# A change to a kernel

A Trainium2 kernel in raw Bass. Each change is traced through the code before it is run; then its result is given, and at the end why.

## The inputs

From the reference program:

~~~python
kernel_name = 'mk_hybrid_d1_jaxref_r8_0b7c15'
~~~

The reference program's inputs, by name, type and shape:

~~~text
L0_attn_a_hidden_states: float32 [8, 512, 128]
L0_attn_a_Wq: float32 [128, 1024]
L0_attn_a_Wk: float32 [128, 1024]
L0_attn_a_Wv: float32 [128, 1024]
L0_attn_a_Wo: float32 [1024, 128]
L0_attn_a_rel_bias_table: float32 [32, 16]
L0_attn_b_Wq: float32 [128, 128]
L0_attn_b_bq: float32 [128]
L0_attn_b_Wk: float32 [128, 128]
L0_attn_b_bk: float32 [128]
L0_attn_b_Wv: float32 [128, 128]
L0_attn_b_bv: float32 [128]
L0_attn_b_dist_emb: float32 [255, 8]
L0_attn_b_Wo: float32 [128, 128]
L0_attn_b_bo: float32 [128]
L0_attn_b_ln_gamma: float32 [128]
L0_attn_b_ln_beta: float32 [128]
L0_ffn_wqkv: float32 [2, 128, 1536]
L0_ffn_q_scale: float32 [2, 64]
L0_ffn_k_scale: float32 [2, 64]
L0_ffn_wo: float32 [2, 512, 128]
L0_ffn_ln_g: float32 [2, 128]
L0_ffn_ln_b: float32 [2, 128]
L0_ffn_w1: float32 [2, 128, 682]
L0_ffn_b1: float32 [2, 682]
L0_ffn_w2: float32 [2, 341, 128]
L0_ffn_b2: float32 [2, 128]
~~~

## The kernel

This version passes the check below. Parts that the changes do not touch are left out, as marked.

~~~python
from contextlib import ExitStack
import numpy as np
import concourse.bass as bass
from concourse import mybir
ALU = mybir.AluOpType
ACT = mybir.ActivationFunctionType
AX = mybir.AxisListType
F32 = mybir.dt.float32
I32 = mybir.dt.int32
P = 128
BATCH, SEQ, DIM = 8, 512, 128
LT = SEQ // P
NT = BATCH * LT
BIG = 3.0e38
# ... lines 15 to 20 left out
HF, DF = 8, 64
# ... lines 22 to 25 left out
HID = 341
CHUNKS = [(0, 128), (128, 128), (256, HID - 256)]
# ... lines 28 to 32 left out
HB, DB = 16, 8
DIST_B = 255
SPLIT_ORDER = ([0, 0, 1, 1, 0, 2], [0, 1, 0, 1, 2, 0])
# ... lines 36 to 46 left out
def program(nc, arg):
# ... lines 48 to 51 left out
    def hold(eng, s, value):
        eng.wait_ge(s, value)
        eng.sem_inc(gate, 1)
# ... lines 55 to 63 left out
    xs = keep("xs", [P, NT, DIM])
    y = keep("y", [P, NT, DIM])
    ident = keep("ident", [P, P])
    ps = stack.enter_context(nc.psum_tensor("ps", [P, 8, 512], F32))
    x_loaded, out_stored = sem("x_loaded"), sem("out_stored")
    ident_ready, phase_done = sem("ident_ready"), sem("phase_done")
    residual_added, gate = sem("residual_added"), sem("gate")
# ... lines 71 to 79 left out
    ln_copied = starting("ln_copied", 2)
    RSQRT_STEPS = 10
    F_BARRIER = [4, 9]
    def add_block(dve, n):
# ... lines 84 to 93 stand in the diff
            nc.vector.scalar_tensor_tensor(t[1], t[0], -0.5, v, ALU.mult, ALU.mult).then_inc(step, 1)
            dve.wait_ge(step, at + 3 + 3 * k)
            nc.vector.scalar_tensor_tensor(out, t[1], 1.5, out, ALU.add, ALU.mult).then_inc(step, 1)
        dve.wait_ge(step, at + RSQRT_STEPS)
    def vector_ln(dve, k, kt=None, src=None, eps=LN_EPS):
        src = xs if src is None else src
        with dve.Fori(0, BATCH // 2) as bb:
            for q in range(2):
# ... lines 102 to 109 left out
                dve.sem_inc(gate, 1)
# ... lines 111 to 113 left out
                at = i * (RSQRT_STEPS + 1)
                nc.vector.tensor_scalar(ln_var[:, q, :], ln_mv[:, q, :, 1], eps, None, ALU.add).then_inc(ln_step, 1)
                dve.wait_ge(ln_step, at + 1)
                rsqrt(dve, ln_rstd[:, q, :], ln_var[:, q, :], [rs_t[:, 0, q, 0:LT], rs_t[:, 1, q, 0:LT]],
                      ln_step, at + 1)
# ... lines 119 to 121 left out
                for j in range(LT):
                    nc.vector.tensor_scalar(ln_rows[:, q, j, :], src[:, b * LT + j, :], ln_mv[:, q, j, 0:1],
                                            ln_rstd[:, q, j:j + 1], ALU.subtract, ALU.mult).then_inc(ln_rows_done, 1)
# ... lines 125 to 130 left out
    def tensor_ln(pe, k, kt):
        with pe.Fori(0, BATCH // 2) as bb:
            for q in range(2):
# ... lines 134 to 136 left out
                for j in range(LT):
                    last = nc.tensor.transpose(ps[:, 6 + q, j * P:(j + 1) * P], ln_rows[:, q, j, :], ident[:, :])
# ... lines 139 to 202 left out
    def sync_attn_a(sp):
        with sp.Fori(0, UNITS_A // 2) as i:
            for q in range(2):
# ... lines 206 to 208 left out
                for n, w in enumerate(("L0_attn_a_Wq", "L0_attn_a_Wk", "L0_attn_a_Wv")):
# ... lines 210 to 221 left out
    def scalar_attn_a_prep(act):
        for c in range(2):
            act.wait_ge(a_dist_filled, c + 1)
            nc.scalar.activation(a_bias[:, c * 512:(c + 1) * 512], ps[0:HA, c, :], ACT.Copy,
                                 scale=-1.0).then_inc(a_dist_moved, 1)
    def tensor_attn_a(pe):
# ... lines 228 to 246 left out
        def scores(u, par, a):
            lt, h = a // 2, a % 2
            if a == 0:
                pe.wait_ge(a_q_moved, u * 2 + 2)
                pe.wait_ge(a_k_moved, u + 1)
            pe.wait_ge(a_biased, u * 8 + a + 15)
            nc.tensor.matmul(ps[:, h, :], a_qT[:, par, h, lt * P:(lt + 1) * P], a_kT[:, par, :], start=True, stop=True).then_inc(a_scored, 1)
        def transpose_probs(u, a):
# ... lines 255 to 257 left out
            for rt in range(LT):
                last = nc.tensor.transpose(ps[:, 2 + r, rt * P:(rt + 1) * P], a_p[:, r, rt * P:(rt + 1) * P],
                                           ident[:, :])
            last.then_inc(a_pT_slot[r].filled, 1)
        def mix_values(u, par, lt):
            if lt == 0:
                pe.wait_ge(a_v_moved, u + 1)
                pe.wait_ge(a_oT_moved, u + 1)
            for h in range(2):
                a_pT_slot[h].wait_moved(pe, u * 4 + lt)
            for rt in range(LT):
                for h in range(2):
                    last = nc.tensor.matmul(ps[64 * h:64 * h + 64, 4 + par, lt * P:(lt + 1) * P],
                                            a_v[:, par, rt, DK * h:DK * h + DK], a_pT[:, lt % 2, h, rt, :],
                                            start=(rt == 0), stop=(rt == LT - 1))
            last.then_inc(a_pv, 1)
        def row_scales(u, par, busy):
# ... lines 275 to 279 left out
            for lt in range(LT):
                for h in range(2):
                    c = lt * 2 + h
                    last = nc.tensor.matmul(ps[64 * h:64 * h + 64, K_BANK, lt * P:(lt + 1) * P],
                                            a_rsum[:, par, c:c + 1].broadcast_to([P, DK]), ident[:, :],
# ... lines 285 to 296 left out
        def step(s, par, first, last):
            if not last:
                project(s + 1, 1 - par, 0 if first else 1)
            for lt in range(LT):
                for h in range(2):
                    transpose_probs(s, lt * 2 + h)
                    if lt < LT - 1:
                        scores(s, par, lt * 2 + 2 + h)
                    elif not last:
                        scores(s + 1, 1 - par, h)
                if lt >= 1:
                    mix_values(s, par, lt - 1)
                elif not first:
                    mix_values(s - 1, 1 - par, LT - 1)
                if lt == 1 and not first:
                    row_scales(s - 1, 1 - par, not last)
# ... lines 313 to 318 left out
        scores(0, 0, 0)
        scores(0, 0, 1)
        a_loop(pe, step)
        mix_values(UNITS_A - 1, 1, LT - 1)
        row_scales(UNITS_A - 1, 1, False)
# ... lines 324 to 327 left out
    def scalar_attn_a(act):
        def move_q(u, par):
            act.wait_ge(a_q_full, u + 1)
            for h in range(2):
                rows = slice(64 * h, 64 * h + 64)
                nc.scalar.activation(a_qT[rows, par, h, :], ps[rows, QV_BANK, :], ACT.Copy,
                                     scale=-1.0).then_inc(a_q_moved, 1)
# ... lines 335 to 343 left out
        def exps(u, par, a):
# ... lines 345 to 347 left out
            nc.scalar.activation(a_p[:, r, :], a_s[:, r, :], ACT.Exp, bias=a_min[:, r:r + 1],
                                 scale=-1.0, accum_out=a_sum[:, par, a:a + 1]).then_inc(a_exped, 1)
        def step(s, par, first, last):
            if not last:
                move_q(s + 1, 1 - par)
            for a in range(8):
# ... lines 354 to 357 left out
                elif not last:
# ... lines 359 to 370 left out
    def vector_attn_a(dve):
# ... lines 372 to 374 left out
        def bias_and_min(u, par, a):
# ... lines 376 to 381 left out
            dve.sem_inc(gate, 1)
            z = TABLE_W - SEQ - lt * P
            nc.vector.tensor_tensor_reduce(out=a_s[:, r, :], in0=ps[:, h, :], in1=a_table[:, par, h, z:z + SEQ],
                                           scale=1.0, scalar=BIG, op0=ALU.add, op1=ALU.min,
                                           accum_out=a_min[:, r:r + 1]).then_inc(a_biased, 1)
        def invert_sums(u, par):
            dve.wait_ge(a_exped, u * 8 + 10)
            nc.vector.reciprocal(a_rsum[:, par, :], a_sum[:, par, :]).then_inc(a_rsum_done, 1)
        def move_out(u, par):
# ... lines 391 to 393 left out
            nc.vector.tensor_tensor(a_oT[:, :], ps[:, 4 + par, :], a_scale[:, :], ALU.mult).then_inc(a_oT_moved, 1)
        def add_to_x(u):
# ... lines 396 to 398 left out
            nc.vector.tensor_tensor(rows, rows, ps[:, QV_BANK, :], ALU.add).then_inc(a_x_added, 1)
        def step(s, par, first, last):
            if not last:
                move_k(s + 1, 1 - par)
            for a in range(8):
                if a < 7:
                    bias_and_min(s, par, a + 1)
                elif not last:
# ... lines 407 to 431 left out
    f_ln = sb("f_ln", [P, 2])
    f_b1 = sb("f_b1", [P, 2, 3])
# ... lines 434 to 438 left out
    f_x = sb("f_x", [P, LT, DIM])
    f_hT = sb("f_hT", [P, SEQ + 1])
    f_sq = sb("f_sq", [P, 2 * INNER])
    f_ss = sb("f_ss", [P, 2, 17])
    f_rn = sb("f_rn", [P, 17])
    f_t = sb("f_t", [P, 2, 17])
# ... lines 445 to 455 left out
    f_sum = sb("f_sum", [P, 2, HF])
    f_rsum = sb("f_rsum", [P, 2, HF])
# ... lines 458 to 460 left out
    f_h2T = sb("f_h2T", [P, SEQ + 1])
    f_st = sb("f_st", [P, 6])
    f_mv = sb("f_mv", [P, 2])
    f_hn = sb("f_hn", [P, DIM])
    f_hnT = sb("f_hnT", [P, DIM])
    f_gelu = sb("f_gelu", [P, 3, P])
    f_hid = sb("f_hid", [P, 3, P])
    f_xb = sb("f_xb", [P, 2, DIM])
# ... lines 469 to 471 left out
    f_x_read = sem("f_x_read")
    f_xT_full, f_xT_moved = sem("f_xT_full"), starting("f_xT_moved", 2)
    f_qk_full, f_squared, f_turned = sem("f_qk_full"), sem("f_squared"), starting("f_turned", 3)
    f_ss_step, f_rsqrt_step, f_rn_ready = starting("f_ss_step", 2), sem("f_rsqrt_step"), sem("f_rn_ready")
# ... lines 476 to 478 left out
    f_scored, f_masked, f_exped = sem("f_scored"), starting("f_masked", 2), starting("f_exped", 4)
    f_pT_full, f_pT_moved, f_pv = starting("f_pT_full", 2), starting("f_pT_moved", 1), starting("f_pv", 4)
    f_inverted, f_scale_full, f_scale_moved = starting("f_inverted", 2), starting("f_scale_full", 2), sem("f_scale_moved")
    f_oT_moved, f_out_full, f_x_mid = starting("f_oT_moved", 1), sem("f_out_full"), sem("f_x_mid")
    f_x2T_full, f_x2T_moved, f_h2_full = sem("f_x2T_full"), starting("f_x2T_moved", 2), sem("f_h2_full")
    f_ln_step, f_hn_ready = sem("f_ln_step"), starting("f_hn_ready", 1)
    f_hnT_full, f_hnT_moved = starting("f_hnT_full", 1), starting("f_hnT_moved", 1)
    f_gate_full, f_value_full, f_gelued, f_hid_ready = (sem("f_gate_full"), sem("f_value_full"), starting("f_gelued", 3),
                                                        starting("f_hid_ready", 3))
    f_ff_full, f_xb_ready, f_y_stored = starting("f_ff_full", 1), sem("f_xb_ready"), starting("f_y_stored", 4)
    SCORES, SCALE, V, VALUE, GATE = 2, 3, 3, 3, 7
    xT, x2T, h2, hnT = (ps[:, 6, n * P:(n + 1) * P] for n in range(4))
    result = ps[:, 7, 3 * P:4 * P]
# ... lines 492 to 517 stand in the diff
            before(l, layer)
            ffn_layer(eng, layer, step)
            if after is not None:
                after(layer)
            barrier(eng, layer + F_BARRIER[call])
# ... lines 523 to 526 left out
    def sync_ffn(sp, call):
# ... lines 528 to 531 left out
        def before(l, layer):
# ... lines 533 to 536 left out
            for c, (at, w) in enumerate(CHUNKS):
                sp.dma_start(f_w2[0:w, c, :], arg["L0_ffn_w2"][l, at:at + w, :]).then_inc(done, 16)
                for half in range(2):
                    sp.dma_start(f_b1[0:w, half, c:c + 1],
                                 arg["L0_ffn_b1"][l, half * HID + at:half * HID + at + w].unsqueeze(1)).then_inc(done, 16)
            sp.dma_start(f_ln[:, 0:1], arg["L0_ffn_ln_g"][l].unsqueeze(1)).then_inc(done, 16)
            sp.dma_start(f_ln[:, 1:2], arg["L0_ffn_ln_b"][l].unsqueeze(1)).then_inc(done, 16)
            sp.dma_start(f_b2[:, :], arg["L0_ffn_b2"][l].unsqueeze(0).broadcast_to([P, DIM])).then_inc(done, 16)
# ... lines 545 to 551 stand in the diff
            hold(sp, f_pv, a.g * 4 + 4)
            sp.dma_start(f_vb[0:WINDOW, 1 - a.par, :], f_v[WINDOW:P, a.par, :]).then_inc(f_vb_loaded[1 - a.par], 16)
        def after(layer):
            for q in range(2):
                hold(sp, f_vb_loaded[q], (layer + 1) * (8 * NT) + 16)
        ffn_layers(sp, call, step, before, after)
    def pool_ffn(pool, call):
        for n, buf in enumerate((f_hT[DIM // 2:P, 0:1], f_h2T[DIM // 2:P, 0:1], f_qT[:, :, :, :], f_kT[:, :, 0:WINDOW],
                                 f_vb[:, :, :], f_pT[:, :, :, :], f_ss[:, 1, :])):
            nc.gpsimd.memset(buf, 1.0 if n == 6 else 0.0).then_inc(f_zeros, 1)
            pool.wait_ge(f_zeros, F_ZEROS * call + n + 1)
        def before(l, layer):
            pool.wait_ge(f_w_loaded, (layer + 1) * (16 * F_LOADS))
            pool.wait_ge(f_const_loaded, 48 * (call + 1))
            for h in range(2):
                swap = slice((1 - h) * 32, (1 - h) * 32 + 32)
                nc.gpsimd.tensor_tensor(f_cs[:, 0, :, :, h * 32:h * 32 + 32], f_angle[:, 0, :, :, h * 32:h * 32 + 32],
                                        f_gain[:, :, h * 32:h * 32 + 32].unsqueeze(1).broadcast_to([P, LT, 2, 32]),
                                        ALU.mult).then_inc(f_tabled, 1)
# ... lines 571 to 590 stand in the diff
                nc.gpsimd.tensor_tensor(f_rot[:, :], f_rc[:, :], f_rs[:, :], ALU.add).then_inc(f_rotated, 1)
                pool.wait_ge(f_rotated, a.g + 2)
                pool.wait_ge(f_rn_ready, a.g + 1)
                pool.wait_ge(f_qkT_full, a.g + 1)
                nc.gpsimd.tensor_tensor(f_qk[:, :].rearrange("p (h d) -> p h d", d=DF),
                                        f_rot[:, :].rearrange("p (h d) -> p h d", d=DF),
                                        f_rn[:, 0:16].unsqueeze(2).broadcast_to([P, 16, DF]),
                                        ALU.mult).then_inc(f_normed, 1)
        ffn_layers(pool, call, step, before)
    def tensor_ffn(pe, call):
        mm = nc.tensor.matmul
        def before(l, layer):
            pe.wait_ge(f_w_loaded, (layer + 1) * (16 * F_LOADS))
            pe.wait_ge(f_zeros, F_ZEROS * (call + 1))
        def scores(b, i):
            if i == 0:
                pe.wait_ge(f_qT_moved, b.g * 2 + 4)
                pe.wait_ge(f_kT_moved, b.g + 2)
            pe.wait_ge(f_masked, b.g * 8 + 2 * i + 2)
            for h in range(2):
                last = mm(ps[:, SCORES, h * KEYS:(h + 1) * KEYS], f_qT[:, h, i, :], f_kT[:, i, b.lt * P:b.lt * P + KEYS],
                          start=True, stop=True)
            last.then_inc(f_scored, 1)
        def transpose_probs(b, i):
            r = i % 2
            pe.wait_ge(f_exped, b.g * 8 + 2 * i + 6)
            pe.wait_ge(f_pT_moved, b.g * 4 + i + 1)
            for h in range(2):
                nc.tensor.transpose(ps[:, 4, h * P:(h + 1) * P], f_p[:, r, h, WINDOW:KEYS], ident[:, :])
                last = nc.tensor.transpose(ps[0:WINDOW, 4, (2 + h) * P:(3 + h) * P], f_p[:, r, h, 0:WINDOW], ident[:, :])
            last.then_inc(f_pT_full, 1)
        def mix_values(b, i):
            if i == 0:
                pe.wait_ge(f_v_moved, b.g + 1)
                pe.wait_ge(f_vb_loaded[b.par], b.g * 8 + (16 if b.par == 0 else 24))
                pe.wait_ge(f_oT_moved, b.g + 1)
            pe.wait_ge(f_pT_moved, b.g * 4 + i + 2)
            for n, vals in enumerate((f_v, f_vb)):
                for h in range(2):
                    c = (2 * i + h) * DF
# ... lines 631 to 694 stand in the diff
                pe.wait_ge(f_kT_moved, a.g + 1)
                h = f_hT[:, a.lt * P:(a.lt + 1) * P]
                mm(ps[:, 0, :], h, f_wqkv[:, 0:INNER], start=True, stop=True)
                mm(ps[:, 1, :], h, f_wqkv[:, INNER:2 * INNER], start=True, stop=True).then_inc(f_qk_full, 1)
            if c is not None:
                pe.wait_ge(f_x2T_moved, c.g * 2 + 4)
                nc.tensor.transpose(h2, f_h2T[:, c.lt * P:(c.lt + 1) * P], ident[:, :]).then_inc(f_h2_full, 1)
            if a is not None:
                if d is not None:
                    pe.wait_ge(f_scale_moved, d.g + 1)
                elif b is not None:
                    pe.wait_ge(f_v_moved, a.g)
                mm(ps[:, V, :], h, f_wqkv[:, 2 * INNER:3 * INNER], start=True, stop=True).then_inc(f_v_full, 1)
            if b is not None:
# ... lines 709 to 728 stand in the diff
                    for i in range(PAIRS_F):
                        last = nc.tensor.transpose(ps[:, k, i * P:(i + 1) * P],
                                                   f_qk[:, k * INNER + i * P:k * INNER + (i + 1) * P], ident[:, :])
# ... lines 732 to 742 stand in the diff
            nc.scalar.activation(out, src, ACT.Copy).then_inc(done, 1)
        def before(l, layer):
            act.wait_ge(f_w_loaded, (layer + 1) * (16 * F_LOADS))
            act.wait_ge(f_zeros, F_ZEROS * (call + 1))
        def exps(b, i):
            r = i % 2
            if i == 0:
                act.wait_ge(f_inverted, b.g + 1)
            act.wait_ge(f_pT_full, b.g * 4 + i + 1)
            for h in range(2):
                act.wait_ge(f_masked, b.g * 8 + 2 * i + h + 3)
                nc.scalar.activation(f_p[:, r, h, :], f_s[:, r, h, :], ACT.Exp, bias=f_min[:, r, h:h + 1], scale=-1.0,
                                     accum_out=f_sum[:, b.par, 2 * i + h:2 * i + h + 1]).then_inc(f_exped, 1)
        def shifted(buf, src, tile, done):
            at, half = tile.lt * P, DIM // 2
            copy(buf[0:half, at:at + P], src[0:half, :], done)
            copy(buf[half:P, at + 1:at + P + 1], src[half:P, :], done)
        def move_probs(b, i):
# ... lines 761 to 777 stand in the diff
                act.wait_ge(f_qk_full, a.g + 1)
                act.wait_ge(f_ss_step, a.g * 2 + 1)
                nc.scalar.activation(f_sq[:, :], ps[:, 0:2, :].rearrange("p b n -> p (b n)"),
                                     ACT.Square).then_inc(f_squared, 1)
# ... lines 782 to 785 left out
                    act.wait_ge(f_vb_loaded[0], a.g * 8 + 8)
                copy(f_v[:, a.par, :], ps[:, V, :], f_v_moved)
            if b is not None:
# ... lines 789 to 803 stand in the diff
            if a is not None:
                act.wait_ge(f_qkT_full, a.g + 2)
# ... lines 806 to 813 stand in the diff
        def before(l, layer):
            dve.wait_ge(f_w_loaded, (layer + 1) * (16 * F_LOADS))
            dve.wait_ge(f_zeros, F_ZEROS * (call + 1))
            dve.wait_ge(f_tabled, (layer + 1) * 4)
        def mask_and_min(b, i):
            r = i % 2
            dve.wait_ge(f_scored, b.g * 4 + i + 1)
            dve.wait_ge(f_exped, b.g * 8 + 2 * i + 2)
            dve.sem_inc(gate, 1)
            for h in range(2):
                nc.vector.tensor_tensor_reduce(out=f_s[:, r, h, :], in0=ps[:, SCORES, h * KEYS:(h + 1) * KEYS],
                                               in1=f_mask[:, 1 if b.lt == 0 else 0, :], scale=1.0, scalar=BIG,
                                               op0=ALU.add, op1=ALU.min, accum_out=f_min[:, r, h:h + 1]
                                               ).then_inc(f_masked, 1)
        def move_probs(b, i):
            dve.wait_ge(f_pT_full, b.g * 4 + i + 3)
            nc.vector.tensor_copy(f_pT[:, i % 2, 0:2, :].rearrange("p h l -> p (h l)"), ps[:, 4, 0:2 * P])
            nc.vector.tensor_copy(f_pT[0:WINDOW, i % 2, 2:4, :].rearrange("p h l -> p (h l)"),
                                  ps[0:WINDOW, 4, 2 * P:4 * P]).then_inc(f_pT_moved, 1)
        qk = ps[:, 0:2, :].rearrange("p b (h d) -> p b h d", d=DF)
        def turn_cos(a):
            dve.wait_ge(f_squared, a.g + 1)
            dve.wait_ge(f_rotated, a.g + 1)
            tt(f_rc[:, :].rearrange("p (b h d) -> p b h d", b=2, d=DF), qk,
               f_cs[:, 0, a.lt, :, :].unsqueeze(2).broadcast_to([P, 2, HF, DF]), ALU.mult).then_inc(f_turned, 1)
        def turn_sin(a):
            out = f_rs[:, :].rearrange("p (b h d) -> p b h d", b=2, d=DF)
            for h in range(2):
                to, src = slice(h * 32, h * 32 + 32), slice((1 - h) * 32, (1 - h) * 32 + 32)
                tt(out[:, :, :, to], qk[:, :, :, src],
                   f_cs[:, 1, a.lt, :, to].unsqueeze(2).broadcast_to([P, 2, HF, 32]), ALU.mult).then_inc(f_turned, 1)
        def sum_squares(a):
            nc.vector.tensor_reduce(f_ss[:, 0, 0:16], f_sq[:, :].rearrange("p (h d) -> p h d", d=DF), AX.X,
                                    ALU.add).then_inc(f_ss_step, 1)
        def clamp_squares(a):
            dve.wait_ge(f_ss_step, a.g * 2 + 3)
            ts(f_ss[:, 1, 0:16], f_ss[:, 0, 0:16], L2_EPS, None, ALU.max).then_inc(f_ss_step, 1)
        def statistics(c):
            at = c.g * 3
            dve.wait_ge(f_h2_full, c.g + 1)
            nc.vector.bn_stats(f_st[:, :], h2).then_inc(f_ln_step, 1)
            dve.wait_ge(f_ln_step, at + 1)
            dve.wait_ge(f_hn_ready, c.g + 1)
            dve.sem_inc(gate, 1)
# ... lines 858 to 864 stand in the diff
            if c is not None:
# ... lines 866 to 875 stand in the diff
                tt(f_oT[:, :], ps[:, 5, :], f_scale[:, :], ALU.mult).then_inc(f_oT_moved, 1)
            if b is not None:
                mask_and_min(b, 0)
            if c is not None:
                statistics(c)
            if a is not None:
                turn_cos(a)
# ... lines 883 to 924 stand in the diff
    UNITS_B = BATCH * HB // QB
    STACK = 6 * DB
    WIN = SEQ + P
    EW = 2 * SEQ
# ... lines 929 to 933 left out
    b_v_all = sb("b_v_all", [P, NT, DIM])
# ... lines 935 to 961 left out
    def sync_b_prep(sp):
# ... lines 963 to 971 left out
        for n, w in enumerate(("L0_attn_b_Wq", "L0_attn_b_Wk", "L0_attn_b_Wv")):
            sp.dma_start(b_w[:, n, :], arg[w]).then_inc(done, 16)
        for n, w in enumerate(("L0_attn_b_bq", "L0_attn_b_bk")):
# ... lines 975 to 992 left out
    def vector_b_prep(dve):
# ... lines 994 to 1000 left out
        chained(nc.vector.tensor_scalar(b_colq[:, :], b_col[:, 0:1], -float(DB) ** -0.5, None, ALU.mult))
        for n in range(2):
            dve.wait_ge(b_e_full, n + 1)
            chained(nc.vector.tensor_scalar(b_e32[:, 0, :], ps[0:STACK, 2 * n:2 * n + 2, :].rearrange("p b n -> p (b n)"),
                                            (1.0, -float(DB) ** -0.5)[n], None, ALU.mult))
# ... lines 1006 to 1009 left out
            chained(nc.vector.tensor_scalar(b_e32[:, 0, :], b_es[:, 0, :], b_pick[:, n, 0:1], None, ALU.mult))
            for k in (1, 2):
                out = b_e[:, n, :] if k == 2 else b_e32[:, 1, :]
                src = b_e32[:, 0, :] if k == 1 else b_e32[:, 1, :]
                chained(nc.vector.scalar_tensor_tensor(out, b_es[:, k, :], b_pick[:, n, k:k + 1], src, ALU.mult, ALU.add))
# ... lines 1015 to 1019 left out
        def step(b, q, i):
            hold(sp, b_v_moved, b + 1)
            sp.dma_start(b_in[:, q, :], b_yT[:, bass.ts(b, SEQ)]).then_inc(b_in_loaded[q], 16)
            hold(sp, b_split, b * 3 + 9)
            for n in range(2):
                sp.dma_start(split_dram[b, n].rearrange("s p t -> p s t"),
                             b_spl[:, q, :, n * SEQ:(n + 1) * SEQ]).then_inc(b_split_stored[q], 16)
# ... lines 1027 to 1031 left out
        def step(b, q, i):
            pe.wait_ge(b_in_loaded[q], i * 16 + 16)
            pe.wait_ge(b_qk_moved, b * 2 + 2)
            pe.wait_ge(b_v_moved, b + 1)
            for n in range(2):
                nc.tensor.matmul(ps[:, 4 * q + n, :], b_w[:, n, :], b_in[:, q, :], start=True, stop=True)
            for rt in range(LT):
                last = nc.tensor.matmul(ps[:, 4 * q + 2, rt * P:(rt + 1) * P], b_in[:, q, rt * P:(rt + 1) * P],
                                        b_w[:, 2, :], start=True, stop=True)
            last.then_inc(b_proj_full, 1)
        b0_loop(pe, step)
    def scalar_b0(act):
        act.wait_ge(b_const_loaded, 16 * B_CONST)
        act.wait_ge(b_e_step, 1)
        def step(b, q, i):
            act.wait_ge(b_proj_full, b + 1)
            act.wait_ge(b_resid, b * 2 + 2)
            nc.scalar.activation(b_qk32[:, q, 0:SEQ], ps[:, 4 * q, :], ACT.Identity, bias=b_colq[:, 0:1],
                                 scale=-float(DB) ** -0.5).then_inc(b_qk_moved, 1)
            nc.scalar.activation(b_qk32[:, q, SEQ:2 * SEQ], ps[:, 4 * q + 1, :], ACT.Identity,
                                 bias=b_col[:, 1:2]).then_inc(b_qk_moved, 1)
# ... lines 1053 to 1060 left out
        def step(b, q, i):
            for k in range(2):
                pool.wait_ge(b_split, b * 3 + 7 + k)
                src = b_qk32[:, q, :] if k == 0 else b_res[:, q, 0, :]
                nc.gpsimd.tensor_tensor(b_res[:, q, k, :], src, b_spl[:, q, k, :], ALU.subtract).then_inc(b_resid, 1)
        b0_loop(pool, step)
    def vector_b0(dve):
        def step(b, q, i):
            dve.wait_ge(b_proj_full, b + 1)
            nc.vector.tensor_tensor(b_v_all[:, bass.ts(b, LT), :], ps[:, 4 * q + 2, :].rearrange("p (t d) -> p t d", t=LT),
                                    b_bv[:, :].unsqueeze(1).broadcast_to([P, LT, DIM]), ALU.add).then_inc(b_v_moved, 1)
        b0_loop(dve, step)
        nc.vector.tensor_tensor(y[:, :, :], y[:, :, :], b_bo[:, :].unsqueeze(1).broadcast_to([P, NT, DIM]),
                                ALU.add).then_inc(b_e_step, 1)
# ... lines 1075 to 1087 left out
    def sync_b1_loads(pool):
        def step(u, q, i):
            hold(pool, b_st_stored[q], i * 32 + 32)
            hold(pool, b_rel_full[0], u * 16 + 16)
            hold(pool, b_rel_full[1], u * 16 + 16)
            for n in range(2):
                for g in range(6):
                    at = (n * 3 + SPLIT_ORDER[n][g]) * (P * SEQ)
                    src = bass.AP(split_dram.tensor, (u // QB) * (6 * P * SEQ) + (u % QB) * (QB * DB * SEQ) + at,
                                  [[SEQ, DB], [DB * SEQ, QB], [1, SEQ]])
                    pool.dma_start(b_st[n][DB * g:DB * g + DB, q, :, :], src).then_inc(b_st_loaded[q], 16)
        unit_loop(pool, step)
    def sync_b1(sp):
        def step(u, q, i):
            hold(sp, b_st_loaded[q], i * 192 + 192)
            for n in range(2):
                sp.dma_start(stack_dram[u, n], b_st[n][:, q, :, :]).then_inc(b_st_stored[q], 16)
            for lt in range(LT):
                for n in range(2):
                    hold(sp, b_rel_moved[n], u * 16 + (lt * QB + QB + 2))
                    dst = bass.AP(rel_dram[n].tensor,
                                  (u // QB) * (LT * HB * P * WIN) + (u % QB) * (QB * P * WIN) + lt * (HB * P * WIN),
                                  [[WIN, P], [P * WIN, QB], [1, WIN]])
                    sp.dma_start(dst, b_stage[n][:, lt % 2, :, :]).then_inc(b_rel_stored[n][lt % 2], 16)
# ... lines 1112 to 1116 left out
    def tensor_b1(pe):
        def step(u, q, i):
            pe.wait_ge(b_st_loaded[q], i * 192 + 192)
            for lt in range(LT):
                at = EW - WIN - lt * P
                for h in range(QB):
                    for n in range(2):
# ... lines 1124 to 1126 left out
                        nc.tensor.matmul(ps[:, bank, :], w, b_e[:, n, at:at + 512], start=True, stop=True)
                        nc.tensor.matmul(ps[:, bank + 1, 0:WIN - 512], w, b_e[:, n, at + 512:at + WIN],
# ... lines 1129 to 1131 left out
        def step(u, q, i):
            for lt in range(LT):
                eng.wait_ge(b_rel_stored[n][lt % 2], u * 32 + (16 * (lt // 2) + 16))
                for h in range(QB):
                    bank = 4 * n + 2 * (h % 2)
                    eng.wait_ge(b_rel_full[n], u * 16 + (lt * QB + h + 33))
                    move(b_stage[n][:, lt % 2, h, :], ps[:, bank:bank + 2, :].rearrange("p b n -> p (b n)")[:, 0:WIN])\
                        .then_inc(b_rel_moved[n], 1)
# ... lines 1140 to 1191 left out
        def step(u, q, i):
            for lt in range(LT):
                hold(sp, c_biased, u * TILES + (QB * lt + 4))
                src = bass.AP(rel_dram[0].tensor, (u // QB) * (LT * HB * P * WIN) + (u % QB) * (QB * P * WIN)
                              + (lt * HB * P * WIN + P - 1), [[WIN - 1, P], [P * WIN, QB], [1, SEQ]])
                sp.dma_start(c_rq[:, lt % 2, :, :], src).then_inc(c_rq_loaded[lt % 2], 16)
        unit_loop(sp, step)
    def tensor_b2(pe):
        def scores(u, q, a):
            lt, h, r = a // QB, a % QB, a % 2
            if a == 0:
                pe.wait_ge(c_loaded[q], (u // 2) * 80 + 80)
            pe.wait_ge(c_biased, u * TILES + (a + 7))
            nc.tensor.matmul(ps[:, r, :], c_st[:, q, 0, h, lt * P:(lt + 1) * P], c_st[:, q, 1, h, :],
                             start=True, stop=False)
            for rt in range(LT):
                last = nc.tensor.matmul(ps[:, r, rt * P:(rt + 1) * P], c_rk[:, q, rt, h, lt * P:(lt + 1) * P],
                                        ident[:, :], start=False, stop=(rt == LT - 1), is_transpose=True)
            last.then_inc(c_scored, 1)
# ... lines 1211 to 1217 left out
        def mix_values(u, q, lt):
            if lt == 0:
                pe.wait_ge(c_v_ready, u * QB + QB)
                pe.wait_ge(c_oT_moved, u + 1)
            for r in range(2):
                c_pT_slot[r].wait_moved(pe, u * 8 + (lt * 2 + 1))
            for rt in range(LT):
                for h in range(QB):
                    last = nc.tensor.matmul(ps[32 * h:32 * h + 32, 4 + q, lt * P:(lt + 1) * P], c_v[:, q, rt, h, :],
                                            c_pT[:, lt % 2, h, rt, :], start=(rt == 0), stop=(rt == LT - 1))
            last.then_inc(c_pv, 1)
        def row_scales(u, q):
            pe.wait_ge(c_inverted, u + 1)
            pe.wait_ge(c_scale_moved, u + 1)
            for lt in range(LT):
                for h in range(QB):
                    a = lt * QB + h
                    last = nc.tensor.matmul(ps[32 * h:32 * h + 32, 6, lt * P:(lt + 1) * P],
                                            c_rsum[:, q, a:a + 1].broadcast_to([P, 32]), ident[:, :],
                                            start=True, stop=True)
            last.then_inc(c_scale_full, 1)
# ... lines 1239 to 1296 left out
    def vector_b2(dve):
        def bias_and_min(u, q, a):
# ... lines 1299 to 1303 left out
            dve.sem_inc(gate, 1)
# ... lines 1305 to 1307 left out
        def invert_sums(u, q):
            dve.wait_ge(c_exped, u * TILES + (TILES + 2))
            nc.vector.reciprocal(c_rsum[:, q, :], c_sum[:, q, :]).then_inc(c_inverted, 1)
        def move_out(u, q):
# ... lines 1312 to 1314 left out
            nc.vector.tensor_tensor(c_oT[:, :], ps[:, 4 + q, :], c_scale[:, :], ALU.mult).then_inc(c_oT_moved, 1)
        def add_to_y(u):
# ... lines 1317 to 1319 left out
            nc.vector.tensor_tensor(rows, rows, ps[:, 7, :], ALU.add).then_inc(c_y_added, 1)
# ... lines 1321 to 1348 left out
    def pool_b3(pool):
        pool.wait_ge(d_loaded, 32)
        def step(b, q, i):
            gain, shift = (d_gain[:, n, :].unsqueeze(1).broadcast_to([P, LT, DIM]) for n in range(2))
            rows = y[:, bass.ts(b, LT), :]
            hold(pool, ln_rows_done, b * LT + (3 * BATCH * LT + 3 * LT))
            nc.gpsimd.tensor_tensor(rows, ln_rows[:, q, :, :], gain, ALU.mult).then_inc(ln_copied, 1)
            hold(pool, ln_copied, b + (3 * BATCH + 3))
            nc.gpsimd.tensor_tensor(rows, rows, shift, ALU.add).then_inc(d_shifted, 1)
# ... lines 1358 to 1388 left out
    def _(pool):
        nc.gpsimd.memset(ident[:, :], 0.0).then_inc(ident_ready, 1)
# ... lines 1391 to 1394 left out
        for s, n in START.items():
            pool.sem_inc(s, n)
# ... lines 1397 to 1456 left out
    def _(dve):
# ... lines 1458 to 1462 left out
        dve.sem_inc(residual_added, 1)
# ... lines 1464 to 1476 left out
        dve.sem_inc(residual_added, 1)
# ... lines 1478 to 1545 left out
~~~

## The check

Each version is built for the chip and then run in the instruction-level simulator with its race detector on. The run must end, and the outputs must be finite and agree with the reference within bounds. A version can fail by a data race, a semaphore race, a deadlock, NaN or inf, wrong values, a read of memory that it has not written, or a refusal by the build. The simulator fills memory that was never written with NaN and refuses most reads of bytes that still belong to an earlier tile.

## Change 1, to the kernel above

~~~diff
--- before.py
+++ after.py
@@ -84,10 +84,12 @@
         flat = "p t d -> p (t d)"
         nc.vector.tensor_tensor(xs[:, :, :].rearrange(flat), xs[:, :, :].rearrange(flat), y[:, :, :].rearrange(flat),
                                 ALU.add).then_inc(residual_added, 1)
-    def rsqrt(dve, out, v, t, step, at):
+    def rsqrt(dve, out, v, t, step, at, meanwhile=None):
         nc.vector.tensor_scalar(out.bitcast(I32), v.bitcast(I32), -0.5, 1597463007.0,
                                 ALU.mult, ALU.add).then_inc(step, 1)
         for k in range(3):
+            if k == 1 and meanwhile is not None:
+                meanwhile()
             dve.wait_ge(step, at + 1 + 3 * k)
             nc.vector.tensor_tensor(t[0], out, out, ALU.mult).then_inc(step, 1)
             dve.wait_ge(step, at + 2 + 3 * k)
@@ -492,26 +494,19 @@
     class Tile:
         def __init__(self, t, layer, lt):
             self.t, self.g, self.lt, self.par, self.layer = t, t + layer * NT, lt, lt % 2, layer
-        def next(self):
-            return Tile(self.t + 1, self.layer, (self.lt + 1) % LT)
-        def is_last(self):
-            return isinstance(self.t, int) and self.t == NT - 1
-    LAGS = {"a": 0, "b": 1, "d": 2, "c": 3}
-    F_PIPE = NT + 3
+    LAGS = {"a": 0, "b": 1, "d": 2, "c": 3, "e": 4}
+    F_PIPE = NT + 4
     def ffn_layer(eng, layer, step):
-        def run(s, m, kinds="abdc"):
+        def run(s, m, kinds="abdce"):
             step(s + layer * F_PIPE, *(Tile(s - LAGS[k], layer, (m - LAGS[k]) % LT) if k in kinds else None
-                                       for k in "abdc"))
-        run(0, 0, "a")
-        run(1, 1, "ab")
-        run(2, 2, "abd")
+                                       for k in "abdce"))
+        for s in range(4):
+            run(s, s, "abdc"[:s + 1])
         with eng.Fori(0, (NT - 4) // 4) as i:
             for q in range(4):
-                run(i * 4 + 3 + q, 3 + q)
-        run(NT - 1, NT - 1)
-        run(NT, NT, "bdc")
-        run(NT + 1, NT + 1, "dc")
-        run(NT + 2, NT + 2, "c")
+                run(i * 4 + 4 + q, 4 + q)
+        for s in range(4):
+            run(NT + s, NT + s, "bdce"[s:])
     def ffn_layers(eng, call, step, before, after=None):
         with eng.Fori(0, DEPTH) as l:
             layer = l + call * DEPTH
@@ -545,7 +540,7 @@
             for n, name in enumerate(("L0_ffn_q_scale", "L0_ffn_k_scale")):
                 row = arg[name][l].unsqueeze(0)
                 sp.dma_start(f_gain[:, n, :], row.broadcast_to([P, DF])).then_inc(done, 16)
-        def step(n, a, b, d, c):
+        def step(n, a, b, d, c, e):
             if a is None:
                 return
             hold(sp, f_v_moved, a.g + 1)
@@ -571,20 +566,17 @@
                 nc.gpsimd.tensor_tensor(f_cs[:, 1, :, :, h * 32:h * 32 + 32], f_angle[:, 1, :, :, h * 32:h * 32 + 32],
                                         f_gain[:, :, swap].unsqueeze(1).broadcast_to([P, LT, 2, 32]),
                                         ALU.mult).then_inc(f_tabled, 1)
-            load_x(Tile(0, layer, 0))
-        def load_x(a):
-            nc.gpsimd.tensor_copy(f_x[:, a.lt, :], y[:, a.t, :]).then_inc(f_x_read, 1)
-        def step(n, a, b, d, c):
+        def step(n, a, b, d, c, e):
+            if a is not None:
+                if e is not None:
+                    pool.wait_ge(f_x2T_full, e.g + 1)
+                    pool.wait_ge(f_xb_ready, e.g + 1)
+                    pool.sem_inc(gate, 1)
+                nc.gpsimd.tensor_copy(f_x[:, a.lt, :], y[:, a.t, :]).then_inc(f_x_read, 1)
             if c is not None:
                 pool.wait_ge(f_x_mid, c.g + 1)
                 pool.wait_ge(f_y_stored, c.g + 3)
                 nc.gpsimd.tensor_tensor(f_xb[:, c.par, :], f_x[:, c.lt, :], f_b2[:, :], ALU.add).then_inc(f_xb_ready, 1)
-            if a is not None and not a.is_last():
-                if c is not None:
-                    pool.wait_ge(f_x2T_full, c.g + 1)
-                    pool.wait_ge(f_xb_ready, c.g + 1)
-                    pool.sem_inc(gate, 1)
-                load_x(a.next())
             if a is not None:
                 pool.wait_ge(f_turned, a.g * 3 + 6)
                 pool.wait_ge(f_normed, a.g + 1)
@@ -631,64 +623,71 @@
                     last = mm(ps[64 * h:64 * h + 64, 5, i * P:(i + 1) * P], vals[:, b.par, c:c + DF],
                               f_pT[:, i % 2, 2 * n + h, :], start=(n == 0), stop=(n == 1))
             last.then_inc(f_pv, 1)
-        def row_scales(a, d, c):
+        def row_scales(a, d, e):
             pe.wait_ge(f_inverted, d.g + 3)
-            if c is not None:
-                pe.wait_ge(f_hid_ready, c.g * 3 + 3)
+            if e is not None:
+                pe.wait_ge(f_hid_ready, e.g * 3 + 3)
             else:
                 pe.wait_ge(f_v_moved, a.g)
             for i in range(HF):
                 last = mm(ps[64 * (i % 2):64 * (i % 2) + 64, SCALE, (i // 2) * P:(i // 2 + 1) * P],
                           f_rsum[:, d.par, i:i + 1].broadcast_to([P, DF]), ident[:, :], start=True, stop=True)
             last.then_inc(f_scale_full, 1)
-        def join_heads(d, c):
+        def join_heads(d, c, e):
             pe.wait_ge(f_oT_moved, d.g + 2)
-            if c is not None:
-                pe.wait_ge(f_y_stored, c.g + 4)
+            if e is not None:
+                pe.wait_ge(f_y_stored, e.g + 4)
+            elif c is not None:
+                pe.wait_ge(f_x_mid, d.g)
             for i in range(PAIRS_F):
                 last = mm(result, f_oT[:, i * P:(i + 1) * P], f_wo[:, i, :], start=(i == 0), stop=(i == PAIRS_F - 1))
             last.then_inc(f_out_full, 1)
-        def mlp_up(a, d, c):
-            pe.wait_ge(f_hnT_moved, c.g + 2)
+        def mlp_up(a, d, e):
+            pe.wait_ge(f_hnT_moved, e.g + 2)
             if d is not None:
                 pe.wait_ge(f_x_mid, d.g + 1)
             else:
-                pe.wait_ge(f_y_stored, c.g + 4)
+                pe.wait_ge(f_y_stored, e.g + 4)
             if a is not None:
                 pe.wait_ge(f_v_moved, a.g + 1)
             elif d is not None:
                 pe.wait_ge(f_scale_moved, d.g + 1)
             else:
-                pe.wait_ge(f_hid_ready, c.g * 3 + 3)
+                pe.wait_ge(f_hid_ready, e.g * 3 + 3)
             for half, full in ((1, f_gate_full), (0, f_value_full)):
                 for n, (at, w) in enumerate(CHUNKS):
                     last = mm(ps[0:w, GATE if half else VALUE, n * P:(n + 1) * P],
                               f_w1[:, half * HID + at:half * HID + at + w], f_hnT[:, :], start=True, stop=True)
                 last.then_inc(full, 1)
-        def mlp_down(c):
-            pe.wait_ge(f_hid_ready, c.g * 3 + 6)
+        def mlp_down(e):
+            pe.wait_ge(f_hid_ready, e.g * 3 + 6)
             for n, (at, w) in enumerate(CHUNKS):
                 last = mm(result, f_hid[0:w, n, :], f_w2[0:w, n, :], start=(n == 0), stop=(n == 2))
             last.then_inc(f_ff_full, 1)
-        def step(n, a, b, d, c):
+        def step(n, a, b, d, c, e):
             if a is not None:
                 pe.wait_ge(f_x_read, a.g + 1)
-                if c is not None:
-                    pe.wait_ge(f_hnT_moved, c.g + 1)
+                if e is not None:
+                    pe.wait_ge(f_hn_ready, e.g + 2)
                 elif b is not None:
                     pe.wait_ge(f_xT_moved, a.g * 2 + 2)
                 nc.tensor.transpose(xT, f_x[:, a.lt, :], ident[:, :]).then_inc(f_xT_full, 1)
             if d is not None:
-                row_scales(a, d, c)
+                row_scales(a, d, e)
+            if e is not None:
+                pe.wait_ge(f_hn_ready, e.g + 2)
+                if a is not None:
+                    pe.wait_ge(f_xT_moved, a.g * 2 + 4)
+                nc.tensor.transpose(hnT, f_hn[:, :], ident[:, :]).then_inc(f_hnT_full, 1)
+            if b is not None:
+                scores(b, 0)
             if c is not None:
                 pe.wait_ge(f_x_mid, c.g + 1)
-                if a is not None:
+                if e is not None:
+                    pe.wait_ge(f_hnT_moved, e.g + 2)
+                else:
                     pe.wait_ge(f_xT_moved, a.g * 2 + 4)
-                else:
-                    pe.wait_ge(f_hnT_moved, c.g + 1)
                 nc.tensor.transpose(x2T, f_x[:, c.lt, :], ident[:, :]).then_inc(f_x2T_full, 1)
-            if b is not None:
-                scores(b, 0)
             if a is not None:
                 pe.wait_ge(f_xT_moved, a.g * 2 + 4)
                 pe.wait_ge(f_qT_moved, a.g * 2 + 2)
@@ -709,20 +708,18 @@
                 transpose_probs(b, 0)
                 scores(b, 1)
             if d is not None:
-                join_heads(d, c)
+                join_heads(d, c, e)
             if b is not None:
                 mix_values(b, 0)
                 transpose_probs(b, 1)
                 scores(b, 2)
-            if c is not None:
-                pe.wait_ge(f_hn_ready, c.g + 2)
-                nc.tensor.transpose(hnT, f_hn[:, :], ident[:, :]).then_inc(f_hnT_full, 1)
+            if e is not None:
+                mlp_up(a, d, e)
             if b is not None:
                 transpose_probs(b, 2)
+                mix_values(b, 1)
                 scores(b, 3)
-                mix_values(b, 1)
-            if c is not None:
-                mlp_up(a, d, c)
+                mix_values(b, 2)
             if a is not None:
                 pe.wait_ge(f_normed, a.g + 2)
                 for k in range(2):
@@ -732,11 +729,9 @@
                 last.then_inc(f_qkT_full, 1)
             if b is not None:
                 transpose_probs(b, 3)
-                mix_values(b, 2)
-            if c is not None:
-                mlp_down(c)
-            if b is not None:
                 mix_values(b, 3)
+            if e is not None:
+                mlp_down(e)
         ffn_layers(pe, call, step, before)
     def scalar_ffn(act, call):
         def copy(out, src, done):
@@ -761,17 +756,21 @@
             act.wait_ge(f_pT_full, b.g * 4 + i + 3)
             nc.scalar.activation(f_pT[:, i % 2, 0:2, :].rearrange("p h l -> p (h l)"), ps[:, 4, 0:2 * P], ACT.Copy)
             copy(f_pT[0:WINDOW, i % 2, 2:4, :].rearrange("p h l -> p (h l)"), ps[0:WINDOW, 4, 2 * P:4 * P], f_pT_moved)
-        def step(n, a, b, d, c):
+        def step(n, a, b, d, c, e):
             if a is not None:
                 act.wait_ge(f_xT_full, a.g + 1)
                 shifted(f_hT, xT, a, f_xT_moved)
-            if c is not None:
-                act.wait_ge(f_x2T_full, c.g + 1)
-                shifted(f_h2T, x2T, c, f_x2T_moved)
             if d is not None:
                 act.wait_ge(f_scale_full, d.g + 3)
                 act.wait_ge(f_oT_moved, d.g + 1)
                 copy(f_scale[:, :], ps[:, SCALE, :], f_scale_moved)
+            if e is not None:
+                act.wait_ge(f_hnT_full, e.g + 2)
+                nc.scalar.activation(f_hnT[:, :], hnT, ACT.Identity, bias=f_ln[:, 1:2],
+                                     scale=f_ln[:, 0:1]).then_inc(f_hnT_moved, 1)
+            if c is not None:
+                act.wait_ge(f_x2T_full, c.g + 1)
+                shifted(f_h2T, x2T, c, f_x2T_moved)
             if b is not None:
                 exps(b, 0)
             if a is not None:
@@ -789,15 +788,10 @@
                 exps(b, 1)
                 move_probs(b, 1)
                 exps(b, 2)
-            if c is not None:
-                act.wait_ge(f_hnT_full, c.g + 2)
-                nc.scalar.activation(f_hnT[:, :], hnT, ACT.Identity, bias=f_ln[:, 1:2],
-                                     scale=f_ln[:, 0:1]).then_inc(f_hnT_moved, 1)
-            if b is not None:
                 exps(b, 3)
-            if c is not None:
-                act.wait_ge(f_gate_full, c.g + 1)
-                act.wait_ge(f_hid_ready, c.g * 3 + 3)
+            if e is not None:
+                act.wait_ge(f_gate_full, e.g + 1)
+                act.wait_ge(f_hid_ready, e.g * 3 + 3)
                 for k, (at, w) in enumerate(CHUNKS):
                     nc.scalar.activation(f_gelu[0:w, k, :], ps[0:w, GATE, k * P:(k + 1) * P], ACT.Gelu,
                                          bias=f_b1[0:w, 1, k:k + 1]).then_inc(f_gelued, 1)
@@ -806,8 +800,6 @@
                 for h in range(2):
                     rows = slice(64 * h, 64 * h + 64)
                     copy(f_qT[rows, h, :, :].rearrange("p i l -> p (i l)"), ps[rows, 0, :], f_qT_moved)
-            if b is not None:
-                move_probs(b, 3)
         ffn_layers(act, call, step, before)
     def vector_ffn(dve, call):
         tt, ts, stt = nc.vector.tensor_tensor, nc.vector.tensor_scalar, nc.vector.scalar_tensor_tensor
@@ -858,7 +850,7 @@
             nc.vector.bn_aggr(f_mv[:, :], f_st[:, :]).then_inc(f_ln_step, 1)
             dve.wait_ge(f_ln_step, at + 2)
             ts(f_ss[:, 1, 16:17], f_mv[:, 1:2], LN_EPS, None, ALU.add).then_inc(f_ln_step, 1)
-        def inverse_roots(n, a, c):
+        def inverse_roots(n, a, c, meanwhile):
             if a is not None:
                 dve.wait_ge(f_ss_step, a.g * 2 + 4)
                 dve.wait_ge(f_normed, a.g + 1)
@@ -866,10 +858,11 @@
                 dve.wait_ge(f_ln_step, c.g * 3 + 3)
                 if a is None:
                     dve.wait_ge(f_normed, c.layer * NT + (NT + 1))
-            rsqrt(dve, f_rn[:, :], f_ss[:, 1, :], [f_t[:, 0, :], f_t[:, 1, :]], f_rsqrt_step, n * RSQRT_STEPS)
+            rsqrt(dve, f_rn[:, :], f_ss[:, 1, :], [f_t[:, 0, :], f_t[:, 1, :]], f_rsqrt_step, n * RSQRT_STEPS,
+                  meanwhile)
             if a is not None:
                 dve.sem_inc(f_rn_ready, 1)
-        def step(n, a, b, d, c):
+        def step(n, a, b, d, c, e):
             if d is not None:
                 dve.wait_ge(f_scale_moved, d.g + 1)
                 dve.wait_ge(f_pv, d.g * 4 + 8)
@@ -883,42 +876,42 @@
             if b is not None:
                 move_probs(b, 0)
                 mask_and_min(b, 1)
-            if a is not None:
-                turn_sin(a)
-                sum_squares(a)
             if d is not None:
                 dve.wait_ge(f_out_full, d.g + 1)
                 tt(f_x[:, d.lt, :], f_x[:, d.lt, :], result, ALU.add).then_inc(f_x_mid, 1)
             if a is not None:
+                sum_squares(a)
+                turn_sin(a)
                 clamp_squares(a)
-            if b is not None:
+            if a is not None or c is not None:
+                inverse_roots(n, a, c, (lambda: mask_and_min(b, 2)) if b is not None else None)
+            elif b is not None:
                 mask_and_min(b, 2)
-            if a is not None or c is not None:
-                inverse_roots(n, a, c)
             if c is not None:
                 dve.wait_ge(f_hnT_full, c.g + 1)
                 ts(f_hn[:, :], h2, f_mv[:, 0:1], f_rn[:, 16:17], ALU.subtract, ALU.mult).then_inc(f_hn_ready, 1)
             if b is not None:
+                move_probs(b, 2)
                 mask_and_min(b, 3)
-                move_probs(b, 2)
-                dve.wait_ge(f_exped, b.g * 8 + 12)
-                dve.wait_ge(f_scale_full, b.g + 1)
-                nc.vector.reciprocal(f_rsum[:, b.par, :], f_sum[:, b.par, :]).then_inc(f_inverted, 1)
-            if c is not None:
-                dve.wait_ge(f_value_full, c.g + 1)
-                dve.wait_ge(f_ff_full, c.g + 1)
-                for k, (at, w) in enumerate(CHUNKS):
-                    dve.wait_ge(f_gelued, c.g * 3 + k + 4)
-                    stt(f_hid[0:w, k, :], ps[0:w, VALUE, k * P:(k + 1) * P], f_b1[0:w, 0, k:k + 1], f_gelu[0:w, k, :],
-                        ALU.add, ALU.mult).then_inc(f_hid_ready, 1)
             if a is not None:
                 dve.wait_ge(f_qkT_full, a.g + 2)
                 nc.vector.tensor_copy(f_kT[:, :, WINDOW + a.lt * P:WINDOW + (a.lt + 1) * P],
                                       ps[:, 1, :].rearrange("p (i l) -> p i l", l=P)).then_inc(f_kT_moved, 1)
-            if c is not None:
-                dve.wait_ge(f_ff_full, c.g + 2)
-                dve.wait_ge(f_xb_ready, c.g + 1)
-                tt(y[:, c.t, :], result, f_xb[:, c.par, :], ALU.add).then_inc(f_y_stored, 1)
+            if b is not None:
+                move_probs(b, 3)
+                dve.wait_ge(f_exped, b.g * 8 + 12)
+                dve.wait_ge(f_scale_full, b.g + 1)
+                nc.vector.reciprocal(f_rsum[:, b.par, :], f_sum[:, b.par, :]).then_inc(f_inverted, 1)
+            if e is not None:
+                dve.wait_ge(f_value_full, e.g + 1)
+                dve.wait_ge(f_ff_full, e.g + 1)
+                for k, (at, w) in enumerate(CHUNKS):
+                    dve.wait_ge(f_gelued, e.g * 3 + k + 4)
+                    stt(f_hid[0:w, k, :], ps[0:w, VALUE, k * P:(k + 1) * P], f_b1[0:w, 0, k:k + 1], f_gelu[0:w, k, :],
+                        ALU.add, ALU.mult).then_inc(f_hid_ready, 1)
+                dve.wait_ge(f_ff_full, e.g + 2)
+                dve.wait_ge(f_xb_ready, e.g + 1)
+                tt(y[:, e.t, :], result, f_xb[:, e.par, :], ALU.add).then_inc(f_y_stored, 1)
         ffn_layers(dve, call, step, before)
     phase.close()
     QB = 4
~~~

### Trace

1. The hunks in order.
   - `rsqrt` gains `meanwhile`, called at `k == 1`.
   - `Tile` loses `next` and `is_last`. `LAGS` gains "e": 4, `F_PIPE` becomes `NT + 4`, and `ffn_layer` gets a new prologue, loop and epilogue.
   - sync: the signature of `step`.
   - gpsimd: `f_x` is loaded inside `step`, gated by e (`f_x2T_full`, `f_xb_ready`).
   - tensor: `row_scales`, `join_heads`, `mlp_up` and `mlp_down` are keyed by e, and the `hnT` transpose moves one step later (banks 3, 6, 7). Probs and mixes are reordered (banks 4, 5).
   - scalar: the `f_hnT` move is early and keyed by e; `move_probs(b, 3)` is removed.
   - vector: `inverse_roots` takes a callback, `sum_squares` goes before `turn_sin`, `move_probs(b, 3)` is added, and the `f_hid` and `y` writes are keyed by e.

2. Schedule with NT = 32. `for s in range(4)` gives kinds a, ab, abd, abdc at steps 0 to 3. The loop has (32-4)//4 = 7 trips of four, so steps 4 to 31 carry all five kinds. The epilogue gives step 32 "bdce", 33 "dce", 34 "ce", 35 "e". That is 36 steps, equal to `F_PIPE`. Kind e runs at steps 4 to 35, tiles 0 to 31, and c at steps 3 to 34. Each tile is visited once per kind; this closes.

3. Is the `f_x` slot reused too early? At step 4, a is tile 4, slot 0, and e is tile 0, slot 0. Its readers are the x2T transpose and the `f_xb` add. The waits `f_x2T_full, e.g + 1` and `f_xb_ready, e.g + 1` cover both, and both were issued in step 3. The `f_x_mid` write precedes them. At step 31 the same holds for tile 27. This closes at those two waits.

4. Can bank 6 collide? At step 4 `xT` waits for `f_hn_ready, e.g + 2` = 2 (start 1), so VectorE has finished reading `h2` of tile 0. `hnT` waits for `f_xT_moved, a.g * 2 + 4`, x2T for `f_hnT_moved, e.g + 2`, and `h2` for `f_x2T_moved`. At step 3, with no e, x2T waits on `f_xT_moved`. At step 32 `hnT` needs only `f_hn_ready` (tile 28's normalization done), since there is no a. This closes.

5. Banks 3 and 7. At step 3 `join_heads` (d.g = 1) waits for `f_x_mid, d.g` = 1, so tile 0's result has been read. From step 4 it waits for `f_y_stored, e.g + 4`, meaning tile e-1 is stored. `mlp_up` waits for `f_x_mid, d.g + 1` and `f_v_moved, a.g + 1`. At step 4 the `row_scales` wait `f_hid_ready` ≥ 3 is met by the starting 3. There V of step 3 is covered by `f_inverted, d.g + 3` = 5: that reciprocal waits for all of step 3's exps, the last of which ScalarE issues after its V copy, and the Trainium skill's PSUM page calls that queue strict FIFO. This closes.

6. Probs. VectorE's `move_probs(b, 3)` writes `f_pT` slot 1 after `f_pT_full` counts transpose 3. TensorE issues that after `mix_values(b, 1)`, the reader of slot 1, and the TensorE page says matmuls complete in program order. `move_probs(b, 2)` follows `mix_values(b, 0)` likewise. Bank 4 is rewritten only after `f_pT_moved`. Removal from ScalarE leaves four increments per tile: 0, 2, 3 on VectorE and 1 on ScalarE. This closes.

7. Does any cycle arise inside one full step? VectorE's callback `mask_and_min(b, 2)` needs `scores(b, 2)`. That needs `join_heads`, `mix_values(b, 0)` and exps of pair 1, and none of those needs the rsqrt under way. `f_normed` needs `f_rn_ready`, which comes after the callback; the qk transposes come after `scores(b, 3)`. `mask_and_min(b, 3)` precedes the `f_kT` copy. `move_probs(b, 3)` follows `f_qkT_full` on both sides. `mlp_down` waits for `f_hid_ready`, which follows `move_probs(b, 3)` on VectorE. No cycle is found in a steady step.

8. Does the rsqrt count keep pace with n? `inverse_roots` passes `n * RSQRT_STEPS`, with `n = s + layer * F_PIPE`. One call makes 1 + 3·3 = 10 increments of `f_rsqrt_step`, which is made with `sem`, not `starting`. The call is guarded by `if a is not None or c is not None:`.
   - Layer 0, step 0: at = 0, count 0; it waits for 1 after one increment. Agrees.
   - Step 4: at = 40, count 40. With `meanwhile` the increments stay at ten, since `mask_and_min` touches `f_masked` and `gate`. Agrees.
   - Step 34 ("ce"): at = 340, count 340, ending at 350. Agrees.
   - Step 35 ("e"): a, c and b are all None, so neither branch runs. No increment is made; the count stays at 350.
   - Next layer, step 0: n = 36, at = 360. The seed raises the count to 351. Then `dve.wait_ge(step, at + 1 + 3 * k)` with k = 0 asks for 361.
   
   In the old code `F_PIPE` was 35 and every one of the 35 steps had a or c, so count and n agreed.

9. Could something else supply the ten? VectorE is stopped at that wait, and the printed increments of `f_rsqrt_step` all come from `rsqrt` on VectorE. The absolute form with `layer * F_PIPE` shows that the count is carried over layers. The old arithmetic was exact, so an unchanged extra increment is not indicated. `DEPTH` is left out, but `layer = l + call * DEPTH` and `F_BARRIER = [4, 9]` give two calls, so a layer after 0 is reached for any positive `DEPTH`. The wait is never met.

10. Who else stops? GpSimd waits for `f_rn_ready, a.g + 1`, which VectorE issues only after rsqrt, then TensorE waits for `f_normed`. All engines stall behind VectorE.

11. The count of `f_ln_step` is clean: it uses `c.g * 3` with three increments per c. Layer 0 shows no race in the places traced. The shortfall of ten in `f_rsqrt_step` at the second layer is certain on every schedule, so the forecast is a hang.

Verdict before the run: it deadlocks (chance of passing: 3 in 100).

### Result

The version deadlocked.

~~~text
DeadlockException: Deadlock detected!
simulate(): machine quiescent with 26 timeline(s) still parked — deadlock:
  core 0 I-10889: parked on SemWait { wait: SyncWait { sync_type: semaphore, id: 157, ant_name: Some("f_rsqrt_step"), wait_mode: sem_ge_reg, wait_value: None, wait_reg: Some("DVE_tmp_10886") }, receive_overhead_ns: 7 }
  core 0 I-1175: parked on SemWait { wait: SyncWait { sync_type: semaphore, id: 158, ant_name: Some("f_rn_ready"), wait_mode: sem_ge_reg, wait_value: None, wait_reg: Some("Pool_tmp_1167") }, receive_overhead_ns: 8 }
  core 0 I-247: parked on SemWait { wait: SyncWait { sync_type: semaphore, id: 162, ant_name: Some("f_v_moved"), wait_mode: sem_ge_reg, wait_value: None, wait_reg: Some("SP_tmp_244") }, receive_overhead_ns: 0 }
  core 0 I-2969: parked on SemWait { wait: SyncWait { sync_type: semaphore, id: 160, ant_name: Some("f_normed"), wait_mode: sem_ge_reg, wait_value: None, wait_reg: Some("PE_tmp_2966") }, receive_overhead_ns: 29 }
[cut]
~~~

## Trying a fix

Step 8 found this fault. The VectorE timeline parked on `f_rsqrt_step` is its unmet 361; GpSimd on `f_rn_ready` and TensorE on `f_normed` are step 10's followers. `F_PIPE` must count steps that call `inverse_roots`; only VectorE's printed `step` uses `n`. The message is cut.

~~~diff
--- before.py
+++ after.py
@@ -496,5 +496,5 @@
             self.t, self.g, self.lt, self.par, self.layer = t, t + layer * NT, lt, lt % 2, layer
     LAGS = {"a": 0, "b": 1, "d": 2, "c": 3, "e": 4}
-    F_PIPE = NT + 4
+    F_PIPE = NT + 3
     def ffn_layer(eng, layer, step):
         def run(s, m, kinds="abdce"):
~~~

Each layer makes 35 calls of ten increments, so layer 1 starts with count 350 and now asks for 351 after its seed. Step 35 shares its `n` with the next layer's step 0, which is harmless because "e" alone never calls `rsqrt`. All 36 steps still run, since their ranges use `NT`. The risk left is a race that the deadlock hid, or a left-out use of `F_PIPE`; the printed bank and slot waits hold, so a pass is likely. Chance of passing: 88 in 100.

The patched version passed the check.

The run confirms the cure: with a stride of 35, layers after the first get past `f_rsqrt_step`, and no hidden race or deadlock shows; it was not run on a chip. The patch gives up no overlap and no part of the change but the new value of `F_PIPE`. "must count" is too strong: it holds while `inverse_roots` passes `n * RSQRT_STEPS` and only `rsqrt` increments `f_rsqrt_step`. Subtracting the layer from `n` there is another place to mend.

## Why change 1 failed

On a semaphore that is not reset between layers, a wait target computed from a position needs a stride equal to the increments made per layer, or the two drift apart by the difference at each layer boundary. This rule comes from the code: `n * RSQRT_STEPS` is an absolute target, and the call is guarded by `a` or `c`. Before the change, each step of a layer had one of them, which kept the count exact. A chip would hang too, since an unsatisfiable semaphore wait is a hang cause in the Trainium skill's hang guide.

The trace in hindsight. The forecast was right, and by the real cause. Step 8 decided it, with step 9 excluding another printed source, and the recount agrees with both. Step 9 met the left-out `DEPTH` by using two calls to reach a later layer; that holds. Step 3's list of the readers of `f_x` leaves out the `xT` transpose, which TensorE issues before the `x2T` transpose of the same tile, so its conclusion stands. The patched version keeps the rest of the printed schedule, so its pass settles in the simulator the doubts of steps 3 to 7 on `f_x`, banks 3, 4, 6 and 7, and cycles; it settles nothing about the chip.

To carry over. When a pipeline gains a stage and a semaphore target is computed from the step number, count how many steps of a layer really make the increments and compare that with the per-layer stride.
